# A change to a kernel

A Trainium2 kernel in raw Bass. Each change is traced through the code before it is run; then its result is given, and at the end why.

## The inputs

From the reference program:

~~~python
kernel_name = 'mk_decoder_postln_d1_seqx_r4_3c8a14'
~~~

The reference program's inputs, by name, type and shape:

~~~text
x: float32 [16, 128, 256]
ctx_1024: float32 [16, 128, 256]
L0_attn_wq: float32 [16, 256, 16]
L0_attn_bq: float32 [16, 1, 16]
L0_attn_wk: float32 [16, 256, 16]
L0_attn_bk: float32 [16, 1, 16]
L0_attn_wv: float32 [16, 256, 16]
L0_attn_bv: float32 [16, 1, 16]
L0_attn_wo: float32 [256, 256]
L0_attn_bo: float32 [256]
L0_xattn_w: float32 [256]
L0_xattn_u: float32 [256]
L0_ffn_Wg: float32 [8, 256]
L0_ffn_W1: float32 [8, 256, 1024]
L0_ffn_b1: float32 [8, 1024]
L0_ffn_W2: float32 [8, 1024, 256]
L0_ffn_b2: float32 [8, 256]
~~~

## The kernel

This version passes the check below. Parts that the changes do not touch are left out, as marked.

~~~python
import itertools
from contextlib import ExitStack
import concourse.bass as bass
from concourse import mybir
F32 = mybir.dt.float32
F32R = mybir.dt.float32r
F16 = mybir.dt.float16
BF16 = mybir.dt.bfloat16
ALU = mybir.AluOpType
ACT = mybir.ActivationFunctionType
AX_X = mybir.AxisListType.X
P = 128
EPS = 1e-5
def decoder_layer(nc, x, ctx_in, wq, wk, wv, wo, cols, bv, bo, wg, w1, b1, w2, b2, out):
    B, S, D = x.shape
    E, _, F = w1.shape
    H = 16
    DH = D // H
    C = D // P
    HC = H // C
    HQ = HC // 2
    FC = F // P
    G = FC // 2
    PAIR = 2
    NPAIR = B // PAIR
    TOK = PAIR * S
    BOTH = 2 * TOK
    VW = DH + 1
    TWO = 2 * DH
    QUADS = PAIR * C * 2
    UNITS = PAIR * C
    PW = C * F // G
    assert S == P and C == 2 and DH == 16 and BOTH == 512 and NPAIR * PAIR == B
    assert len(JOIN) == NPAIR
    VISITS = JOIN[-1] + E
    KEPT = range(E, JOIN[-2] + E)
    def active(n):
        return [p for p in range(NPAIR) if JOIN[p] <= n < JOIN[p] + E]
    def ring(n):
        return sorted(active(n), key=lambda p: p % 3)
    def units(n):
        return FC if len(active(n)) == 2 else G
    def plan():
        ups = [(n, u) for n in range(VISITS) for u in range(units(n))]
        lines, downs = [[] for _ in range(VISITS)], 0
        for g, (n, u) in enumerate(ups):
            lines[n].append(("U", n, u))
            while downs + LAG + (ups[downs][1] == 0) <= g:
                lines[n].append(("D",) + ups[downs])
                downs += 1
        return lines[:-1] + [lines[-1] + [("D",) + unit for unit in ups[downs:]]]
    ITEMS = plan()
    LINE = [item for line in ITEMS for item in line]
    LAST_DOWN = [max(i for i, (kind, m, _) in enumerate(LINE) if kind == "D" and m == n) for n in range(VISITS)]
    def table(n):
        if n == 0:
            return FREE_FIRST
        return FREE[len(active(n - 1)) - 1][len(active(n)) - 1]
    def splits(n, k):
        return [(n + d, i, q) for d, i, q in table(n).get(k, []) if n + d < VISITS and n + d not in KEPT]
    def loads(n, k):
        return [(n + d, i, q) for d, i, q in table(n).get(k, []) if n + d in KEPT]
    def up_before(i):
        return [LINE[i - 1][1:]] if i > 0 and LINE[i - 1][0] == "U" else []
    def ended(i):
        return [(n, [p for p in range(NPAIR) if n == JOIN[p] + E - 1]) for n in range(VISITS - 1) if LAST_DOWN[n] == i]
    FIRST_UNIT = list(itertools.accumulate((units(n) for n in range(VISITS)), initial=0))
    FIRST_ITEM = list(itertools.accumulate((len(line) for line in ITEMS), initial=0))
    PIECES = FIRST_PIECES + [piece for n in range(VISITS) for k in range(len(ITEMS[n])) for piece in splits(n, k)]
    EVACUATED = list(itertools.accumulate((PAIR * len(active(n)) for n in range(VISITS)), initial=0))
    def last_reader(n, q):
        return FIRST_UNIT[n] + (q + 1) * (units(n) // G) - 1
    def places(p):
        if p == 0:
            return {}
        if p <= len(EARLY):
            return EARLY[p - 1]
        return {s: FIRST_ITEM[JOIN[p]] + at for s, at in STEADY.items()}
    AT = [places(p) for p in range(NPAIR)]
    def steps(item):
        return [(p, s) for p in range(NPAIR) for s, at in AT[p].items() if at == item]
    with ExitStack() as ctx:
        def sb(name, shape, dt=F32):
            return ctx.enter_context(nc.sbuf_tensor(name, shape, dt))
        def sem(name):
            return ctx.enter_context(nc.semaphore(name))
# ... lines 87 to 124 left out
        neg_max = sb("neg_max", [P, QUADS, HQ])
        probs = sb("probs", [P, 2, 2, HQ, S])
# ... lines 127 to 172 left out
        up_two = ctx.enter_context(nc.psum_tensor("up_ps", [P, 2, BOTH], F32))
        down_two = ctx.enter_context(nc.psum_tensor("down_ps", [P, 2, 512], F32))
        bank_two = [ctx.enter_context(nc.psum_tensor(f"bank{i}", [P, 2, 512], F32)) for i in range(2)]
        up_ps = [up_two[:, i] for i in range(2)]
        down_ps = [down_two[:, i] for i in range(2)]
        bank = [bank_two[i // 2][:, i % 2] for i in range(4)]
        def piece(w, i, q):
            if i == 0:
                return w[:].rearrange("p (c f) -> p c f", c=C)[:, :, q * F // G:(q + 1) * F // G]
            return w[:].rearrange("p (c d) -> p c d", c=FC)[:, q * FC // G:(q + 1) * FC // G, :]
        w_parts = nc.dram_tensor("w_parts", [E, 2, 2, G, P, PW], F32, kind="Internal").ap()
        def by_piece(t, i):
            return t.rearrange("p (c f) -> p c f", c=C if i == 0 else FC // G)
        def raw(m, i):
            return w_raw[:, m % RAW].rearrange("p (c f) -> p c f", c=C if i == 0 else FC // G)
        def turn_of(n):
            return n if n < E else n - len(KEPT)
        def sequence(n, i, q):
            return PIECES.index((n, i, q))
        def by_chunk(t):
            return t.rearrange("p (c n) -> p c n", c=C)
        def by_head(t):
            return t.rearrange("p (h t) -> p h t", h=HQ)
        def by_tile(t):
            return t.rearrange("p (j d) -> p j d", j=PAIR)
        def by_cjt(t):
            return t.rearrange("p (c j t) -> p c j t", c=C, j=PAIR)
# ... lines 200 to 221 left out
        v_step = sem("v_step")
        scores_ps = sem("scores_ps")
        max_ready = sem("max_ready")
        shifted = sem("shifted")
        probs_ready = sem("probs_ready")
        pt_ps = sem("pt_ps")
        pt_hi_ready = sem("pt_hi_ready")
        pt_ready = sem("pt_ready")
# ... lines 230 to 280 left out
        kept_loaded = [[sem(f"kept_loaded{i}_{q}") for q in range(G)] for i in range(2)]
        up_done = sem("up_done")
        gelu_done = sem("gelu_done")
        h_hi_ready = sem("h_hi_ready")
        h_ready = sem("h_ready")
        down_done = sem("down_done")
        added = sem("added")
        CONSTS = 10
        def first(p):
            return p == 0
        def second(p):
            return p == 1
        def head_banks(p):
            if second(p):
                return down_ps[0], down_ps[1], down_ps[0], up_ps[0]
            return bank[0 if first(p) else 3], bank[2], bank[1], bank[3]
        def logits_bank(b):
            return bank[0] if first(b) else bank[2]
        def gate_banks(b):
            return (down_ps[1], down_ps[1]) if first(b) else (bank[1], bank[3]) if second(b) else (bank[0], bank[0])
        def score_banks(p, u):
            if first(p) and u == 1:
                return up_two, down_two
            if second(p) and u < 2:
                return bank_two[1], down_two
            return bank_two
        def by_tile_head(t, half=0):
            return t[:, :, half * 2 * S:(half + 1) * 2 * S].rearrange("p b (a t) -> p b a t", a=2)
        def half(p, u):
            return 0 if first(p) else u % 2
        def turned(p, u):
            return (up_ps, down_ps, bank[2:4], up_ps)[u] if first(p) else bank[2:4] if u % 2 == 0 else bank[0:2]
        def value_bank(p, u):
            return bank[u % 2] if first(p) else bank[2 - 2 * (u % 2)]
        def values_by_head(t):
            return t[:].rearrange("p j (h e) -> p j h e", h=H)
        block = ctx.enter_context(nc.Block())
        @block.sync
        def _(sp):
            def load_x(p):
                sp.wait_ge(xt_ps, p)
                sp.wait_ge(x_bo_ready, p)
                sp.dma_start(x_in[:], x[PAIR * p:PAIR * (p + 1)].rearrange("j s d -> s j d")).then_inc(x_loaded, 16)
            def load_ctx(p):
                sp.wait_ge(ctx_t_ps, p)
                sp.dma_start(ctx_sb[:], ctx_in[PAIR * p:PAIR * (p + 1)].rearrange("j s d -> s j d")).then_inc(ctx_loaded, 16)
            def load_piece(m):
                if m >= len(PIECES):
                    return
                n, i, q = PIECES[m]
                if m >= RAW:
                    before, which, part = PIECES[m - RAW]
                    sp.wait_ge((w1_ready, w2_ready)[which], G * turn_of(before) + part + 1)
                if i == 0:
                    src = w1[n % E].rearrange("(c p) f -> p c f", p=P)[:, :, q * F // G:(q + 1) * F // G]
                else:
                    src = w2[n % E].rearrange("(c p) d -> p c d", p=P)[:, q * FC // G:(q + 1) * FC // G, :]
                sp.dma_start(raw(m, i), src).then_inc(raw_loaded[m % RAW], 16)
            def keep(n, i, q):
                sp.wait_ge((w1_ready, w2_ready)[i], G * n + q + 1)
                for part, t in enumerate(((w1_hi, w1_lo), (w2_hi, w2_lo))[i]):
                    sp.dma_start(by_piece(w_parts[n, i, part, q], i), piece(t, i, q).bitcast(F32)).then_inc(kept[i][q], 16)
            def load_kept(n, i, q):
                sp.wait_ge(kept[i][q], 16 * 2 * E)
                sp.wait_ge((up_done, down_done)[i], last_reader(n - 1, q) + 1)
                for part, t in enumerate(((w1_hi, w1_lo), (w2_hi, w2_lo))[i]):
                    sp.dma_start(piece(t, i, q).bitcast(F32), by_piece(w_parts[n % E, i, part, q], i)).then_inc(kept_loaded[i][q], 16)
            def store(p):
                sp.wait_ge(out_ready, p + 1)
                sp.dma_start(out[PAIR * p:PAIR * (p + 1)].rearrange("j s d -> s j d"), acc[:, p % 2]).then_inc(stored, 16)
# ... lines 351 to 375 left out
            for n in range(VISITS):
                for k in range(len(ITEMS[n])):
# ... lines 378 to 384 left out
                    for p, s in steps(FIRST_ITEM[n] + k):
                        if s == QK and p > 1 and p + 1 < NPAIR:
                            load_x(p + 1)
                        if s == WO and p + 1 < NPAIR:
                            load_ctx(p + 1)
                    for _, left in ended(FIRST_ITEM[n] + k - STORE_AFTER):
# ... lines 391 to 395 left out
        def _(pe):
            def product(ps, hi, lo, rhs_hi, rhs_lo, first=True, last=True):
                nc.tensor.matmul(ps, hi, rhs_hi, start=first, stop=False)
                nc.tensor.matmul(ps, hi, rhs_lo, start=False, stop=False)
                return nc.tensor.matmul(ps, lo, rhs_hi, start=False, stop=last)
            def project(ps, which, c):
                for kc in range(C):
                    cols = slice(c * P, (c + 1) * P)
                    mm = product(ps, proj_hi[:, which, kc, cols], proj_lo[:, which, kc, cols],
                                 xt_hi[:, kc, :], xt_lo[:, kc, :], kc == 0, kc == C - 1)
                return mm
            def project_rows(ps, which, j, rows_hi, rows_lo):
                for kc in range(C):
                    rows = slice(j * S, (j + 1) * S)
                    mm = product(ps, rows_hi[:, kc, rows], rows_lo[:, kc, rows],
                                 proj_hi[:, which, kc, :], proj_lo[:, which, kc, :], kc == 0, kc == C - 1)
                return mm
            def turn(dst, src):
                for c in range(C):
                    for j in range(PAIR):
                        mm = nc.tensor.transpose(dst[:, c, j * S:(j + 1) * S], src[:, j, c * P:(c + 1) * P], ident[:])
                return mm
            def scores(p, u):
                c, j = divmod(u, PAIR)
                rows = slice(j * S, (j + 1) * S)
                if j == 0:
                    pe.wait_ge(kd_ready, C * p + c + 1)
                if u == 2 and not first(p):
                    pe.wait_ge(att_ready, UNITS * p + 2)
                    if second(p - 1):
                        pe.wait_ge(x2_biased, p)
                if u >= 2 and first(p):
                    pe.wait_ge(shifted, (0, 0, 2, 6)[u])
                for last, (q, k) in enumerate(((q_hi, 0), (q_hi, 1), (q_lo, 0))):
                    for r in range(HC // 2):
                        at = slice(r * TWO, (r + 1) * TWO)
                        mm = nc.tensor.matmul(by_tile_head(score_banks(p, u)[r // 2], half(p, u))[:, r % 2], q[at, c, rows],
                                              kd[at, k, c, :, rows], start=last == 0, stop=last == 2)
                        if last == 2 and r % 2:
                            mm.then_inc(scores_ps, 1)
            def turn_probs(p, u):
                if u % 2 == 0:
                    pe.wait_ge(shifted, QUADS * p + 2 * u + 4)
                if second(p) and u == 1:
                    pe.wait_ge(route_step, 1)
                for i in range(2):
                    g = 2 * u + i
                    pe.wait_ge(probs_ready, QUADS * p + (g + 1))
                    for h in range(HQ):
                        mm = nc.tensor.transpose(by_head(turned(p, u)[i])[:, h, :], probs[:, u % 2, i, h, :], ident[:])
                    mm.then_inc(pt_ps, 1)
            def weigh_values(p, u):
                c, j = divmod(u, PAIR)
                if u == 0:
                    pe.wait_ge(v_step, 5 * (p + 1))
                if first(p) and u < 2:
                    pe.wait_ge(shifted, QUADS)
                if first(p) and u >= 2:
                    pe.wait_ge(att_ready, u - 1)
                for i in range(2):
                    pe.wait_ge(pt_ready, QUADS * p + (2 * u + i + 1))
                    for h in range(HQ):
                        slot = i * HQ + h
                        ps = value_bank(p, u)[:, slot * 3 * VW:(slot + 1) * 3 * VW]
                        head = c * HC + i * HQ + h
                        hi, lo = pt_hi[:, u % 2, i, h, :], pt_lo[:, u % 2, i, h, :]
                        nc.tensor.matmul(ps, hi, v_cat[:, j, head, :], start=True, stop=False, skip_group_check=True)
                        mm = nc.tensor.matmul(ps[:, 0:2 * VW], lo, v_cat[:, j, head, 0:2 * VW], start=False, stop=True,
                                              skip_group_check=True)
                    mm.then_inc(pv_ps, 1)
            def attend(p, s):
                x_ps, k_bank, q_bank, v_bank = head_banks(p)
                if s == X:
                    pe.wait_ge(x_loaded, 16 * (p + 1))
                    turn(by_chunk(x_ps), x_in).then_inc(xt_ps, 1)
                if s == QK:
                    if first(p):
                        pe.wait_ge(proj_ready, 2)
                    if p > 1:
                        pe.wait_ge(ctx_t_ready, p)
                    if p > 2:
                        pe.wait_ge(route_step, 5 * (p - 1) + 1)
                    pe.wait_ge(xt_ready, p + 1)
                    project(by_chunk(k_bank)[:, 0, :], 1, 0)
                    project(by_chunk(k_bank)[:, 1, :], 1, 1).then_inc(k_ps, 1)
                    project(by_chunk(q_bank)[:, 0, :], 0, 0)
                    project(by_chunk(q_bank)[:, 1, :], 0, 1).then_inc(q_ps, 1)
                if s == V:
                    if first(p):
                        pe.wait_ge(proj_ready, 4)
                    project_rows(by_tile(v_bank)[:, 0, :], 2, 0, xt_hi, xt_lo)
                    project_rows(by_tile(v_bank)[:, 1, :], 2, 1, xt_hi, xt_lo).then_inc(v_ps, 1)
                if s == SCORES[0]:
                    pe.wait_ge(q_ready, p + 1)
                    pe.wait_ge(v_step, 5 * p + 1)
                    if p > 1:
                        pe.wait_ge(route_step, 5 * (p - 1) + 1)
                    if p > 2:
                        pe.wait_ge(x2_biased, p)
                for u in range(UNITS):
                    if s == SCORES[u]:
                        scores(p, u)
                    if s == TURN[u]:
                        turn_probs(p, u)
                    if s == VALUES[u]:
                        weigh_values(p, u)
                if s == ATT:
                    pe.wait_ge(att_ready, UNITS * (p + 1))
                    turn(by_chunk(bank[2]), att).then_inc(att_t_ps, 1)
                if s == WO:
                    pe.wait_ge(att_t_ready, p + 1)
                    project_rows(by_tile(bank[3])[:, 0, :], 3, 0, att_hi, att_lo)
                    project_rows(by_tile(bank[3])[:, 1, :], 3, 1, att_hi, att_lo).then_inc(wo_ps, 1)
                if s == CTX:
                    pe.wait_ge(ctx_loaded, 16 * (p + 1))
                    turn(by_chunk(bank[1]), ctx_sb).then_inc(ctx_t_ps, 1)
                if s == Y1:
                    pe.wait_ge(y1_ready, p + 1)
                    turn(by_chunk(bank[0]), y1).then_inc(y1t_ps, 1)
                if s == BACK:
                    pe.wait_ge(mix_ready, p + 1)
                    for j in range(PAIR):
                        for c in range(C):
                            mm = nc.tensor.transpose(by_tile(bank[0])[:, j, c * P:(c + 1) * P], mix[:, c, j, :], ident[:])
                    mm.then_inc(x2_ps, 1)
            def route(b, part):
                if part == 0:
# ... lines 523 to 525 left out
                    for c in range(C):
                        for t in range(PAIR):
                            mm = nc.tensor.transpose(bank[c][:, t * S:(t + 1) * S], x2_all[:, b % 2, t, c * P:(c + 1) * P], ident[:])
                        mm.then_inc(x2t_ps, 1)
                if part == 1:
                    if first(b):
                        pe.wait_ge(dve_setup, DVE_SETUP)
                    if b < 2:
# ... lines 534 to 557 left out
            def tokens(t, kc, n):
                at = [p % 3 for p in ring(n)]
                if len(at) == 1:
                    return t[:, kc, at[0], :]
                return t[:, kc, at[0]:at[1] + 1:at[1] - at[0], :]
            def weights(n, i, q):
                if n in KEPT:
                    pe.wait_ge(kept_loaded[i][q], 16 * 2 * (n - E + 1))
                else:
                    pe.wait_ge((w1_ready, w2_ready)[i], G * turn_of(n) + q + 1)
            def up(n, u):
                unit = FIRST_UNIT[n] + u
                if u == 0:
# ... lines 571 to 573 left out
                    if n == 0:
                        pe.wait_ge(v_step, 5 + 1)
                weights(n, 0, u * G // units(n))
                if unit >= 2:
# ... lines 578 to 590 left out
            def down(n, u):
# ... lines 592 to 595 left out
                for k in range(2 // pairs):
                    c = u if pairs == 2 else 2 * u + k
                    for a in range(pairs):
                        if c == 0 and n > 0 and a < len(active(n - 1)):
                            pe.wait_ge(added, EVACUATED[n - 1] + PAIR * (a + 1))
                        for j in range(PAIR):
# ... lines 602 to 605 left out
                            nc.tensor.matmul(ps, hi, w2l[:, c, :], start=False, stop=False, skip_group_check=True)
                            mm = nc.tensor.matmul(ps, lo, w2h[:, c, :], start=False, stop=c == FC - 1 and j == PAIR - 1,
                                                  skip_group_check=True)
                mm.then_inc(down_done, 1)
            pe.wait_ge(masks_made, MASKS)
            for p, s in FIRST_ORDER:
                attend(p, s)
                if s in ROUTE:
                    route(p, ROUTE.index(s))
            for n in range(VISITS):
                for k, (kind, visit, u) in enumerate(ITEMS[n]):
                    if kind == "U":
                        up(visit, u)
                    else:
                        down(visit, u)
                    for part in FIRST_ROUTE.get(FIRST_ITEM[n] + k, []):
                        route(0, part)
                    for p, s in steps(FIRST_ITEM[n] + k):
                        attend(p, s)
                        if s in ROUTE:
                            route(p, ROUTE.index(s))
        @block.scalar
        def _(act):
            def attend(p, s):
                x_ps, k_bank, q_bank, _ = head_banks(p)
                if s == X:
                    act.wait_ge(xt_ps, p + 1)
                    nc.scalar.activation(xt_hi[:], by_chunk(x_ps), ACT.Copy).then_inc(xt_hi_ready, 1)
                if s == K_COPY:
                    act.wait_ge(k_ps, p + 1)
                    for dst in (k_both[:, 0], k_hi):
                        for c in range(C):
                            a = nc.scalar.activation(dst[:, c, :], by_chunk(k_bank)[:, c, :], ACT.Identity,
                                                     bias=bqk[:, 1, c:c + 1])
                    a.then_inc(k_hi_ready, 1)
                if s == Q_COPY:
                    act.wait_ge(q_ps, p + 1)
                    for dst in (q_all, q_hi):
                        for c in range(C):
                            a = nc.scalar.activation(dst[:, c, :], by_chunk(q_bank)[:, c, :], ACT.Identity,
                                                     bias=bq_scaled[:, c:c + 1], scale=DH ** -0.5)
                    a.then_inc(q_hi_ready, 1)
                for u in range(UNITS):
                    if s == EXPS[u]:
                        for i in range(2):
                            act.wait_ge(shifted, QUADS * p + (2 * u + i + 1))
                            nc.scalar.activation(probs[:, u % 2, i], probs[:, u % 2, i], ACT.Exp).then_inc(probs_ready, 1)
                    if s == TURN[u]:
                        for i in range(2):
                            g = 2 * u + i
                            act.wait_ge(pt_ps, QUADS * p + (g + 1))
                            if u > 1:
                                act.wait_ge(pv_ps, QUADS * p + (g - 3))
                            nc.scalar.activation(pt_hi[:, u % 2, i], by_head(turned(p, u)[i]), ACT.Copy).then_inc(pt_hi_ready, 1)
                if s == ATT:
                    act.wait_ge(att_t_ps, p + 1)
                    nc.scalar.activation(att_hi[:], by_chunk(bank[2]), ACT.Copy).then_inc(att_hi_ready, 1)
                if s == CTX:
                    act.wait_ge(ctx_t_ps, p + 1)
                    nc.scalar.activation(ctx_t[:], by_cjt(bank[1]), ACT.Copy).then_inc(ctx_t_ready, 1)
                if s == XEXP:
                    act.wait_ge(y1t_ps, p + 1)
                    k = by_cjt(bank[0])
                    nc.scalar.activation(inc_b[:, :, :, 2:S], k[:, :, :, 1:S - 1], ACT.Exp, scale=-1.0).then_inc(exp_minus_ready, 1)
                    nc.scalar.activation(exp_k[:], k, ACT.Exp).then_inc(exp_k_ready, 1)
                    for c in range(C):
                        nc.scalar.activation(exp_uk[:, c], k[:, c], ACT.Exp, bias=wu[:, 1, c:c + 1])
                    a = nc.scalar.activation(y1t[:], k, ACT.Copy)
                    a.then_inc(exps_ready, 1)
            def route(b, part):
                if part == 0:
                    for c in range(C):
                        act.wait_ge(x2t_ps, C * b + (c + 1))
                        nc.scalar.activation(x2t_hi[:, c, b % 3, :], bank[c][:, 0:TOK], ACT.Copy).then_inc(x2t_hi_ready, 1)
                if part == 3:
                    act.wait_ge(route_step, 5 * b + 3)
                    nc.scalar.activation(route_exps[:], logits[:], ACT.Exp).then_inc(route_exp, 1)
                if part == 4:
                    act.wait_ge(gate_t_ps, b + 1)
                    nc.scalar.activation(gate_t[:], gate_banks(b)[0][0:3 * E, 0:TOK], ACT.Copy).then_inc(gate_t_ready, 1)
            def hidden_hi(n, u):
                unit = FIRST_UNIT[n] + u
                act.wait_ge(gelu_done, unit + 1)
                if unit >= HALF:
                    act.wait_ge(down_done, unit - HALF + 1)
                nc.scalar.activation(h_hi[:, unit % HALF, :], h_all[:, unit % HALL, :], ACT.Copy).then_inc(h_hi_ready, 1)
            def hidden(n, u):
                unit, e = FIRST_UNIT[n] + u, n % E
                act.wait_ge(up_done, unit + 1)
                if unit >= HALL:
                    act.wait_ge(h_ready, unit - HALL + 1)
                for k in range(FC // units(n)):
                    col, wide = e * FC + u * FC // units(n) + k, BOTH * units(n) // FC
                    a = nc.scalar.activation(h_all[:, unit % HALL, k * wide:(k + 1) * wide],
                                             up_ps[unit % 2][:, k * wide:(k + 1) * wide],
                                             ACT.Gelu_apprx_tanh, bias=b1_all[:, col:col + 1])
                a.then_inc(gelu_done, 1)
            def split_hi(n, i, q):
                m = sequence(n, i, q)
                act.wait_ge(raw_loaded[m % RAW], 16 * (m // RAW + 1))
                if i == 1 and n > 0:
                    act.wait_ge(down_done, last_reader(n - 1, q) + 1)
                if 0 < n < E:
                    act.wait_ge(kept[i][q], 16 * 2 * n)
                nc.scalar.activation(piece((w1_hi, w2_hi)[i], i, q), raw(m, i), ACT.Copy)\
                    .then_inc((w1_hi_ready, w2_hi_ready)[i], 1)
            def split_projection(i):
                nc.scalar.activation(proj_hi[:, i], projections[:, i], ACT.Copy).then_inc(proj_hi_ready, 1)
            attend(0, X)
            for i in range(4):
                act.wait_ge(proj_loaded[i // 2], 16 * 2)
                split_projection(i)
            act.wait_ge(consts_loaded, 16 * CONSTS)
            nc.scalar.activation(bq_scaled[:], bqk[:, 0, :], ACT.Copy, scale=DH ** -0.5).then_inc(act_setup, 1)
            nc.scalar.activation(b2_hi[:], b2_raw[:], ACT.Copy).then_inc(act_setup, 1)
            nc.scalar.activation(wg_both[:, :, 0, :], wg_raw[:], ACT.Copy).then_inc(act_setup, 1)
            act.wait_ge(act_setup, 3)
            for p, s in FIRST_ORDER[1:]:
                attend(p, s)
                if first(p) and s == V:
                    nc.scalar.activation(decay[:, 0, :], wu[:, 0, :], ACT.Exp, scale=-1.0)
                    nc.scalar.activation(decay[:, 1, :], wu[:, 0, :], ACT.Exp).then_inc(decay_ready, 1)
                for i, q in FIRST_SPLIT.get((p, s), []):
                    split_hi(0, i, q)
# ... lines 730 to 746 left out
        def _(dve):
            def low(dst, src, hi):
                return nc.vector.tensor_tensor(dst, src, hi.bitcast(F32), ALU.subtract)
            def moments_of(src, which, step, base):
                tiles = len(src)
                for j in range(tiles):
                    i = nc.vector.bn_stats(stats[:, j, :], src[j])
                i.then_inc(step, 1)
                dve.wait_ge(step, 2 * base + 1)
                nc.vector.tensor_copy(spare[:, which:which + 1], stats[:, 0, 1:2])
                for j in range(tiles):
                    i = nc.vector.bn_aggr(moments[:, which, j, :], stats[:, j, :])
                i.then_inc(step, 1)
            def norm(src, dst, which, rstd_done, base):
                dve.wait_ge(rstd_done, base + 1)
                for j in range(len(src)):
                    i = nc.vector.tensor_scalar(dst[j], src[j], moments[:, which, j, 0:1], rstd[:, which, j:j + 1],
                                                ALU.subtract, ALU.mult)
                return i
            def diagonal(p, c):
                if c == 0:
                    dve.wait_ge(k_rest_ready, p + 1)
                for a in range(2):
                    i = nc.vector.tensor_scalar(kd[:, :, c, a, :], k_both[:, :, c, :], parity[:, a:a + 1], None, ALU.mult)
                i.then_inc(kd_ready, 1)
            def scan(i, state, inc):
                for c in range(C):
                    for j in range(PAIR):
                        o = nc.vector.tensor_tensor_scan(state[:, c, j, :], decay_row[:, i, c, :], inc[:, c, j, :],
                                                         0.0, ALU.mult, ALU.add)
                return o
            def attend(p, s):
                x_ps, _, _, v_bank = head_banks(p)
                if s == X_LOW:
                    dve.wait_ge(xt_hi_ready, p + 1)
                    low(xt_lo[:], by_chunk(x_ps), xt_hi[:]).then_inc(xt_ready, 1)
                if s == K_LOW:
                    dve.wait_ge(k_hi_ready, p + 1)
                    low(k_both[:, 1], k_both[:, 0], k_hi[:]).then_inc(k_rest_ready, 1)
                if s == Q_LOW:
                    dve.wait_ge(q_hi_ready, p + 1)
                    low(q_lo[:], q_all[:], q_hi[:]).then_inc(q_ready, 1)
                for c in range(C):
                    if s == DIAGONAL[c]:
                        diagonal(p, c)
                if s == V_ADD:
                    dve.wait_ge(v_ps, p + 1)
                    for j in range(PAIR):
                        i = nc.vector.tensor_tensor(v_all[:, j], by_tile(v_bank)[:, j], bv_all[:], ALU.add)
                    i.then_inc(v_step, 1)
                for u in range(UNITS):
                    c, j = divmod(u, PAIR)
                    if s == SHIFT[u]:
                        for i in range(2):
                            g = 2 * u + i
                            dve.wait_ge(scores_ps, QUADS * p + (g + 1 if first(p) else 4 * (u // 2) + 4))
                            nc.vector.tensor_reduce(neg_max[:, g, :].rearrange("p (b a) -> p b a", b=2),
                                                    by_tile_head(score_banks(p, u)[i], half(p, u)), AX_X, ALU.max, negate=True).then_inc(max_ready, 1)
                        for i in range(2):
                            g = 2 * u + i
                            dve.wait_ge(max_ready, QUADS * p + (g + 1))
                            if u >= 2:
                                dve.wait_ge(pt_ps, QUADS * p + (g - 3))
                            nc.vector.tensor_tensor(probs[:, u % 2, i].rearrange("p (b a) t -> p b a t", b=2),
                                                    by_tile_head(score_banks(p, u)[i], half(p, u)),
                                                    neg_max[:, g, :].rearrange("p (b a o) -> p b a o", b=2, o=1).to_broadcast([P, 2, 2, S]),
                                                    ALU.add).then_inc(shifted, 1)
                    if s == TURN[u]:
                        for i in range(2):
                            g = 2 * u + i
                            dve.wait_ge(pt_hi_ready, QUADS * p + (g + 1))
                            nc.vector.tensor_tensor(pt_lo[:, u % 2, i], by_head(turned(p, u)[i]), pt_hi[:, u % 2, i], ALU.subtract)\
                                .then_inc(pt_ready, 1)
                    if s == VALUES[u]:
                        dve.wait_ge(pv_ps, QUADS * p + (2 * u + 2))
                        parts = value_bank(p, u)[:, 0:HC * 3 * VW].rearrange("p (h k e) -> p h e k", h=HC, k=3)
                        rows = pv_sum[:, u % 2]
# ... lines 824 to 827 left out
                        nc.vector.tensor_tensor(att[:, j, c * P:(c + 1) * P].rearrange("p (h e) -> p h e", h=HC), rows[:, :, 0:DH],
                                                inv_sum[:, u, :].rearrange("p (h a) -> p h a", a=1).to_broadcast([P, HC, DH]),
                                                ALU.mult).then_inc(att_ready, 1)
                if s == ATT:
                    dve.wait_ge(att_hi_ready, p + 1)
                    low(att_lo[:], by_chunk(bank[2]), att_hi[:]).then_inc(att_t_ready, 1)
                if s == WO:
                    dve.wait_ge(wo_ps, p + 1)
                    dve.wait_ge(x_bo_ready, p + 1)
                    nc.vector.tensor_tensor(y1[:], by_tile(bank[3]), x_bo[:], ALU.add).then_inc(y1_sum, 1)
                    dve.wait_ge(y1_sum, p + 1)
                    moments_of([y1[:, j] for j in range(PAIR)], 0, ln1_step, p)
# ... lines 840 to 871 left out
                if s == NORM2:
                    norm([by_tile(bank[0])[:, j] for j in range(PAIR)], [x2_all[:, p % 2, j] for j in range(PAIR)], 1, ln2_rstd, p).then_inc(x2_ready, 1)
            def over_experts(v):
                return v[:].rearrange("p (t a) -> p t a", a=1).to_broadcast([P, PAIR, E])
            def route(b, part):
                if part == 0:
                    for c in range(C):
                        dve.wait_ge(x2t_hi_ready, C * b + (c + 1))
                        low(x2t_lo[:, c, b % 3, :], bank[c][:, 0:TOK], x2t_hi[:, c, b % 3, :]).then_inc(x2t_ready, 1)
                if part == 2:
                    dve.wait_ge(logits_ps, b + 1)
# ... lines 883 to 905 left out
            def hidden_lo(n, u):
                unit = FIRST_UNIT[n] + u
                dve.wait_ge(h_hi_ready, unit + 1)
                low(h_lo[:, unit % HALF, :], h_all[:, unit % HALL, :], h_hi[:, unit % HALF, :]).then_inc(h_ready, 1)
            def add_expert(n):
                dve.wait_ge(down_done, FIRST_UNIT[n + 1])
                for a, p in enumerate(ring(n)):
                    if n == JOIN[p]:
                        dve.wait_ge(x2_biased, p + 1)
                        if p >= 2:
                            dve.wait_ge(stored, 16 * (p - 1))
                    for t in range(PAIR):
                        nc.vector.scalar_tensor_tensor(out=acc[:, p % 2, t, :], in0=by_tile(down_ps[a])[:, t, :],
                                                       scalar=gate[:, p % 3, t, n % E:n % E + 1],
                                                       in1=x2_all[:, p % 2, t, :] if n == JOIN[p] else acc[:, p % 2, t, :],
                                                       op0=ALU.mult, op1=ALU.add).then_inc(added, 1)
            def split_lo(n, i, q):
                m = sequence(n, i, q)
                dve.wait_ge((w1_hi_ready, w2_hi_ready)[i], G * turn_of(n) + q + 1)
                low(piece((w1_lo, w2_lo)[i], i, q), raw(m, i), piece((w1_hi, w2_hi)[i], i, q))\
                    .then_inc((w1_ready, w2_ready)[i], 1)
            def finish(p, part):
                tiles = [acc[:, p % 2, t] for t in range(PAIR)]
                if part == 0:
                    dve.wait_ge(added, EVACUATED[JOIN[p] + E])
                    moments_of(tiles, 2, ln3_step, p)
                else:
                    norm(tiles, tiles, 2, ln3_rstd, p).then_inc(out_ready, 1)
            def split_projection(i):
                dve.wait_ge(proj_hi_ready, i + 1)
                low(proj_lo[:, i], projections[:, i], proj_hi[:, i]).then_inc(proj_ready, 1)
            nc.vector.memset(inc_a[:, :, :, 0:2], 0.0)
            nc.vector.memset(inc_b[:, :, :, 0:2], 0.0)
            nc.vector.memset(v_hi[:, :, :, DH:VW], 1.0)
            nc.vector.memset(v_mid[:, :, :, DH:VW], 0.0)
            nc.vector.memset(v_lo[:, :, :, DH:VW], 0.0)
            nc.vector.memset(ones[:], 1.0).then_inc(dve_setup, 1)
            dve.wait_ge(dve_setup, 1)
            nc.vector.tensor_tensor_scan(ramp[:], ones[:], ones[:], 0.0, ALU.mult, ALU.add).then_inc(dve_setup, 1)
            dve.wait_ge(dve_setup, 2)
            nc.vector.tensor_scalar(ramp[:], ramp[:], -2.0, 0.0, ALU.add, ALU.max)
            attend(0, X_LOW)
            for i in range(4):
                split_projection(i)
            dve.wait_ge(masks_made, MASKS)
            nc.vector.tensor_reduce(parity[:], head_mask[:].rearrange("p (g a) -> p a g", a=2), AX_X, ALU.add).then_inc(parity_ready, 1)
            dve.wait_ge(parity_ready, 1)
            for p, s in FIRST_ORDER[2:]:
                attend(p, s)
                if first(p) and s == ATT:
                    dve.wait_ge(act_setup, 3)
                    dve.wait_ge(masks_made, MASKS + 2)
                    low(wg_both[:, :, 1, :], wg_raw[:], wg_both[:, :, 0, :])
                    nc.vector.tensor_scalar(b2_raw[:], b2_raw[:], third[:, 0:1], None, ALU.mult)
                    nc.vector.tensor_scalar(third[:, 1:2], third[:, 0:1], -2.0, 1.0, ALU.mult, ALU.add).then_inc(dve_setup, 1)
                    dve.wait_ge(dve_setup, DVE_SETUP - 2)
                    nc.vector.scalar_tensor_tensor(out=b2_all[:], in0=b2_hi[:].bitcast(F32), scalar=third[:, 1:2], in1=b2_raw[:],
                                                   op0=ALU.mult, op1=ALU.add).then_inc(dve_setup, 1)
                if first(p) and s == ATT:
                    dve.wait_ge(decay_ready, 1)
                    for i in range(2):
                        for c in range(C):
                            a = nc.vector.tensor_scalar(decay_row[:, i, c, :], ones[:], decay[:, i, c:c + 1], None, ALU.mult)
                    a.then_inc(dve_setup, 1)
                    dve.wait_ge(dve_setup, DVE_SETUP)
                if s in ROUTE:
                    route(p, ROUTE.index(s))
            for n in range(VISITS):
                for k in range(len(ITEMS[n])):
# ... lines 975 to 982 left out
                    for p, s in steps(FIRST_ITEM[n] + k):
                        attend(p, s)
                        if s in ROUTE:
                            route(p, ROUTE.index(s))
                    for visit, i, q in splits(n, k):
                        split_lo(visit, i, q)
# ... lines 989 to 995 left out
        def _(pool):
            def root(which, tiles, step, eps_done, rstd_done, base):
                pool.wait_ge(step, 2 * base + 2)
                nc.gpsimd.tensor_tensor(var_eps[:, which, 0:tiles], moments[:, which, 0:tiles, 1], eps_row[:, 0:tiles],
                                        ALU.add).then_inc(eps_done, 1)
                pool.wait_ge(eps_done, base + 1)
                nc.gpsimd.tensor_tensor(rstd[:, which, 0:tiles], var_eps[:, which, 0:tiles], power[:, 0:tiles],
                                        ALU.pow).then_inc(rstd_done, 1)
            def attend(p, s):
                if s == X_BIAS:
                    pool.wait_ge(x_loaded, 16 * (p + 1))
                    if not first(p):
                        pool.wait_ge(y1_sum, p)
                    for j in range(PAIR):
                        i = nc.gpsimd.tensor_tensor(x_bo[:, j], x_in[:, j], bo_all[:], ALU.add)
                    i.then_inc(x_bo_ready, 1)
                if s == WO:
                    root(0, PAIR, ln1_step, ln1_eps, ln1_rstd, p)
                if s == V_SPLIT:
                    if second(p):
                        pool.wait_ge(x2t_ready, C)
                    pool.wait_ge(v_step, 5 * p + 1)
                    nc.gpsimd.tensor_copy(v_hi[:, :, :, 0:DH], values_by_head(v_all)).then_inc(v_step, 1)
                    pool.wait_ge(v_step, 5 * p + 2)
                    nc.gpsimd.tensor_tensor(values_by_head(v_all), values_by_head(v_all), v_hi[:, :, :, 0:DH], ALU.subtract).then_inc(v_step, 1)
                    pool.wait_ge(v_step, 5 * p + 3)
                    nc.gpsimd.tensor_copy(v_mid[:, :, :, 0:DH], values_by_head(v_all)).then_inc(v_step, 1)
                    pool.wait_ge(v_step, 5 * p + 4)
                    nc.gpsimd.tensor_tensor(v_lo[:, :, :, 0:DH], values_by_head(v_all), v_mid[:, :, :, 0:DH], ALU.subtract).then_inc(v_step, 1)
                if s == BACK:
                    root(1, PAIR, ln2_step, ln2_eps, ln2_rstd, p)
            def split_lo(n, i, q):
                m = sequence(n, i, q)
                pool.wait_ge((w1_hi_ready, w2_hi_ready)[i], G * n + q + 1)
                nc.gpsimd.tensor_tensor(piece((w1_lo, w2_lo)[i], i, q), raw(m, i), piece((w1_hi, w2_hi)[i], i, q).bitcast(F32),
                                        ALU.subtract).then_inc((w1_ready, w2_ready)[i], 1)
            def finish(b):
                root(2, PAIR, ln3_step, ln3_eps, ln3_rstd, b)
# ... lines 1034 to 1061 left out
            finish(NPAIR - 1)
(X, X_LOW, X_BIAS, QK, K_COPY, Q_COPY, K_LOW, Q_LOW, DIAG_0, DIAG_1, V, V_ADD, V_SPLIT,
 S_0, S_1, S_2, S_3, M_0, M_1, M_2, M_3, E_0, E_1, E_2, E_3, T_0, T_1, T_2, T_3, W_0, W_1, W_2, W_3,
 ATT, CTX, WO, NORM1, Y1, XEXP, REC_0, REC_1, REC_2, REC_3, BACK, NORM2,
 R_TURN, R_LOGITS, R_MAX, R_GATE, R_GATE_T, R_BIAS) = range(51)
DIAGONAL = (DIAG_0, DIAG_1)
SCORES, SHIFT = (S_0, S_1, S_2, S_3), (M_0, M_1, M_2, M_3)
EXPS, TURN, VALUES = (E_0, E_1, E_2, E_3), (T_0, T_1, T_2, T_3), (W_0, W_1, W_2, W_3)
RECUR = (REC_0, REC_1, REC_2, REC_3)
ROUTE = (R_TURN, R_LOGITS, R_MAX, R_GATE, R_GATE_T, R_BIAS)
JOIN = (0, 5, 9, 13, 17, 21, 25, 29)
STEADY = {X: -66, X_LOW: -65, X_BIAS: -65, QK: -63, K_COPY: -63, Q_COPY: -63, K_LOW: -62, DIAG_0: -62, Q_LOW: -61, V: -60,
          V_ADD: -59, V_SPLIT: -58, S_0: -57, M_0: -57, S_1: -57, M_1: -57, DIAG_1: -53, E_0: -52, E_1: -52, T_0: -49, T_1: -48, W_0: -45, W_1: -43,
          S_2: -41, M_2: -41, S_3: -41, M_3: -41, E_2: -36, E_3: -36, T_2: -33, T_3: -32, W_2: -29, W_3: -27,
          ATT: -24, CTX: -23, WO: -21, NORM1: -19, Y1: -18, XEXP: -18, REC_0: -18, REC_1: -16, REC_2: -14, REC_3: -13,
          BACK: -9, NORM2: -7, R_TURN: -5, R_LOGITS: -3, R_MAX: -2, R_GATE: 0, R_GATE_T: 3, R_BIAS: 5}
EARLY = [
    {T_0: 1, T_1: 1, W_0: 4, W_1: 5, S_2: 8, M_2: 8, S_3: 8, M_3: 8, E_2: 11, E_3: 11, T_2: 14, T_3: 15, W_2: 17, W_3: 18, ATT: 20, CTX: 20,
     WO: 22, NORM1: 24, Y1: 25, XEXP: 25, REC_0: 25, REC_1: 26, REC_2: 28, REC_3: 28, BACK: 31, NORM2: 31, R_TURN: 33,
     R_LOGITS: 34, R_MAX: 35, R_GATE: 41, R_GATE_T: 50, R_BIAS: 51},
    {X: 26, X_LOW: 27, X_BIAS: 27, QK: 29, K_COPY: 29, Q_COPY: 29, K_LOW: 30, DIAG_0: 32, Q_LOW: 32, V: 32, V_ADD: 34, V_SPLIT: 35,
     S_0: 37, M_0: 37, S_1: 37, M_1: 37, DIAG_1: 40, E_0: 41, E_1: 41, T_0: 44, T_1: 45, W_0: 48, W_1: 49, S_2: 53, M_2: 53, S_3: 53, M_3: 53, E_2: 57, E_3: 57,
     T_2: 60, T_3: 61, W_2: 64, W_3: 65, ATT: 68, CTX: 69, WO: 71, NORM1: 73, Y1: 76, XEXP: 76, REC_0: 76, REC_1: 77, REC_2: 79,
     REC_3: 80, BACK: 84, NORM2: 85, R_TURN: 87, R_LOGITS: 89, R_MAX: 90, R_GATE: 91, R_GATE_T: 95, R_BIAS: 97}]
LAG = 3
HALL, HALF, RAW = 3, 4, 12
NORM3_AFTER, STORE_AFTER = 3, 5
FIRST_PIECES = [(0, 0, 0), (0, 0, 1), (0, 0, 2), (0, 0, 3), (0, 1, 0), (0, 1, 1), (0, 1, 2)]
FREE_FIRST = {0: [(0, 1, 3)], 1: [(1, 0, 0)], 2: [(1, 0, 1)], 3: [(1, 0, 2)]}
FREE = [[{0: [(0, 0, 3)], 1: [(1, 0, 0)], 2: [(0, 1, 0)], 3: [(0, 1, 1)], 4: [(1, 0, 1)], 5: [(0, 1, 2)], 6: [(1, 0, 2)],
          7: [(0, 1, 3)]},
         {0: [(0, 0, 3)], 2: [(0, 1, 0)], 3: [(0, 1, 1)], 4: [(1, 0, 0)], 5: [(0, 1, 2)], 7: [(0, 1, 3)], 8: [(1, 0, 1)],
          11: [(1, 1, 0)], 12: [(1, 0, 2)], 15: [(1, 1, 1)], 16: [(1, 0, 3)]}],
        [{1: [(1, 0, 0)], 2: [(0, 1, 2)], 3: [(1, 0, 1)], 5: [(1, 0, 2)], 6: [(0, 1, 3)]},
         {2: [(0, 1, 2)], 3: [(1, 0, 0)], 6: [(0, 1, 3)], 7: [(1, 0, 1)], 10: [(1, 1, 0)], 11: [(1, 0, 2)], 14: [(1, 1, 1)],
          15: [(1, 0, 3)]}]]
FIRST_ORDER = ([(0, s) for s in (X, X_LOW, X_BIAS, QK, K_COPY, Q_COPY, K_LOW, Q_LOW, DIAG_0, DIAG_1, V, V_ADD, V_SPLIT,
                                 S_0, M_0, S_1, M_1, S_2, M_2, E_0, E_1, T_0, E_2, S_3, M_3, T_1, W_0, E_3, T_2, W_1, T_3, W_2)]
               + [(1, X), (0, W_3), (1, X_LOW), (0, ATT), (0, CTX), (0, WO), (1, QK), (1, K_COPY), (0, NORM1), (1, K_LOW), (0, Y1),
                  (1, DIAG_0), (0, XEXP), (1, Q_COPY), (1, V), (0, REC_0), (0, REC_1), (0, REC_2), (0, REC_3), (1, V_ADD),
                  (0, BACK), (1, Q_LOW), (0, NORM2), (1, DIAG_1), (1, S_0), (1, S_1), (0, R_TURN), (1, M_0), (1, M_1), (1, X_BIAS), (1, V_SPLIT),
                  (1, E_0), (1, E_1), (0, R_MAX), (0, R_GATE)])
FIRST_ROUTE = {0: [1], 6: [4], 8: [5]}
FIRST_SPLIT = {(0, E_1): [(0, 0), (0, 1)], (0, T_1): [(0, 2), (0, 3)], (0, E_3): [(1, 0), (1, 1), (1, 2)]}
MASKS = 6
DVE_SETUP = 5
def kernel(**inputs):
    import numpy as _np
    import concourse.bacc as _bacc
    from concourse.bass_utils import run_bass_kernel_spmd as _run
    a = {k.replace("L0_", ""): _np.asarray(v) for k, v in inputs.items()}
    D = a["x"].shape[2]
    E, F = a["ffn_b1"].shape
    by_in = lambda w: w.transpose(1, 0, 2).reshape(D, D)
    laid = {
        "x": a["x"], "ctx": a["ctx_1024"],
        "wq": by_in(a["attn_wq"]), "wk": by_in(a["attn_wk"]), "wv": by_in(a["attn_wv"]), "wo": a["attn_wo"].T,
        "cols": _np.stack([a[k].reshape(D // 128, 128).T for k in ("attn_bq", "attn_bk", "xattn_w", "xattn_u")], axis=1),
        "bv": a["attn_bv"].reshape(D), "bo": a["attn_bo"],
        "wg": a["ffn_Wg"].T.reshape(D // 128, 128, E),
        "w1": a["ffn_W1"],
        "b1": a["ffn_b1"].reshape(E, F // 128, 128).transpose(2, 0, 1).reshape(128, E * F // 128),
        "w2": a["ffn_W2"], "b2": a["ffn_b2"],
    }
    nc = _bacc.Bacc("TRN2", target_bir_lowering=False, num_devices=1)
    arrays, args = {}, []
    for name, v in laid.items():
        arrays[f"in_{name}_dram"] = _np.ascontiguousarray(v)
        args.append(nc.dram_tensor(f"in_{name}_dram", v.shape, mybir.dt.from_np(v.dtype), kind="ExternalInput").ap())
    out = nc.dram_tensor("out_dram", a["x"].shape, F32, kind="ExternalOutput").ap()
    decoder_layer(nc, *args, out)
    return _run(nc, [arrays], core_ids=[0]).results[0]["out_dram"]
~~~

## The check

Each version is built for the chip and then run in the instruction-level simulator with its race detector on. The run must end, and the outputs must be finite and agree with the reference within bounds. A version can fail by a data race, a semaphore race, a deadlock, NaN or inf, wrong values, a read of memory that it has not written, or a refusal by the build. The simulator fills memory that was never written with NaN and refuses most reads of bytes that still belong to an earlier tile.

## Change 1, to the kernel above

~~~diff
--- before.py
+++ after.py
@@ -293,7 +293,9 @@
         def head_banks(p):
             if second(p):
                 return down_ps[0], down_ps[1], down_ps[0], up_ps[0]
-            return bank[0 if first(p) else 3], bank[2], bank[1], bank[3]
+            if first(p):
+                return bank[0], bank[2], bank[1], up_ps[0]
+            return bank[3], bank[2], bank[1], bank[3]
         def logits_bank(b):
             return bank[0] if first(b) else bank[2]
         def gate_banks(b):
@@ -307,9 +309,9 @@
         def by_tile_head(t, half=0):
             return t[:, :, half * 2 * S:(half + 1) * 2 * S].rearrange("p b (a t) -> p b a t", a=2)
         def half(p, u):
-            return 0 if first(p) else u % 2
+            return u // 3 if first(p) else u % 2
         def turned(p, u):
-            return (up_ps, down_ps, bank[2:4], up_ps)[u] if first(p) else bank[2:4] if u % 2 == 0 else bank[0:2]
+            return (down_ps, up_ps)[u % 2] if first(p) else bank[2:4] if u % 2 == 0 else bank[0:2]
         def value_bank(p, u):
             return bank[u % 2] if first(p) else bank[2 - 2 * (u % 2)]
         def values_by_head(t):
@@ -424,8 +426,10 @@
                     pe.wait_ge(att_ready, UNITS * p + 2)
                     if second(p - 1):
                         pe.wait_ge(x2_biased, p)
-                if u >= 2 and first(p):
-                    pe.wait_ge(shifted, (0, 0, 2, 6)[u])
+                if first(p) and u == 1:
+                    pe.wait_ge(v_step, 1)
+                if first(p) and u == 2:
+                    pe.wait_ge(probs_ready, 2)
                 for last, (q, k) in enumerate(((q_hi, 0), (q_hi, 1), (q_lo, 0))):
                     for r in range(HC // 2):
                         at = slice(r * TWO, (r + 1) * TWO)
@@ -434,8 +438,12 @@
                         if last == 2 and r % 2:
                             mm.then_inc(scores_ps, 1)
             def turn_probs(p, u):
-                if u % 2 == 0:
-                    pe.wait_ge(shifted, QUADS * p + 2 * u + 4)
+                if first(p) and u == 0:
+                    pe.wait_ge(probs_ready, 4)
+                if first(p) and u >= 2:
+                    pe.wait_ge(pt_ready, 2 * (u - 1))
+                if not first(p) and u % 2 == 0:
+                    pe.wait_ge(shifted, QUADS * (p - 1) + 2 * u + 4)
                 if second(p) and u == 1:
                     pe.wait_ge(route_step, 1)
                 for i in range(2):
@@ -449,7 +457,7 @@
                 if u == 0:
                     pe.wait_ge(v_step, 5 * (p + 1))
                 if first(p) and u < 2:
-                    pe.wait_ge(shifted, QUADS)
+                    pe.wait_ge(probs_ready, QUADS)
                 if first(p) and u >= 2:
                     pe.wait_ge(att_ready, u - 1)
                 for i in range(2):
@@ -487,7 +495,8 @@
                     project_rows(by_tile(v_bank)[:, 1, :], 2, 1, xt_hi, xt_lo).then_inc(v_ps, 1)
                 if s == SCORES[0]:
                     pe.wait_ge(q_ready, p + 1)
-                    pe.wait_ge(v_step, 5 * p + 1)
+                    if not first(p):
+                        pe.wait_ge(v_step, 5 * p + 1)
                     if p > 1:
                         pe.wait_ge(route_step, 5 * (p - 1) + 1)
                     if p > 2:
@@ -646,9 +655,19 @@
                                                      bias=bq_scaled[:, c:c + 1], scale=DH ** -0.5)
                     a.then_inc(q_hi_ready, 1)
                 for u in range(UNITS):
-                    if s == EXPS[u]:
+                    if s == EXPS[u] and first(p):
                         for i in range(2):
-                            act.wait_ge(shifted, QUADS * p + (2 * u + i + 1))
+                            g = 2 * u + i
+                            act.wait_ge(max_ready, g + 1)
+                            if u >= 2:
+                                act.wait_ge(pt_ps, g - 3)
+                            for h in range(HQ):
+                                a = nc.scalar.activation(probs[:, u % 2, i, h, :], by_tile_head(score_banks(p, u)[i], half(p, u))[:, h // 2, h % 2],
+                                                         ACT.Exp, bias=neg_max[:, g, h:h + 1])
+                            a.then_inc(probs_ready, 1)
+                    if s == EXPS[u] and not first(p):
+                        for i in range(2):
+                            act.wait_ge(shifted, QUADS * (p - 1) + (2 * u + i + 1))
                             nc.scalar.activation(probs[:, u % 2, i], probs[:, u % 2, i], ACT.Exp).then_inc(probs_ready, 1)
                     if s == TURN[u]:
                         for i in range(2):
@@ -799,10 +818,10 @@
                     if s == SHIFT[u]:
                         for i in range(2):
                             g = 2 * u + i
-                            dve.wait_ge(scores_ps, QUADS * p + (g + 1 if first(p) else 4 * (u // 2) + 4))
+                            dve.wait_ge(scores_ps, QUADS * p + (g + 1 if first(p) and u < 2 else 4 * (u // 2) + 4))
                             nc.vector.tensor_reduce(neg_max[:, g, :].rearrange("p (b a) -> p b a", b=2),
                                                     by_tile_head(score_banks(p, u)[i], half(p, u)), AX_X, ALU.max, negate=True).then_inc(max_ready, 1)
-                        for i in range(2):
+                        for i in range(0 if first(p) else 2):
                             g = 2 * u + i
                             dve.wait_ge(max_ready, QUADS * p + (g + 1))
                             if u >= 2:
@@ -950,7 +969,7 @@
             dve.wait_ge(masks_made, MASKS)
             nc.vector.tensor_reduce(parity[:], head_mask[:].rearrange("p (g a) -> p a g", a=2), AX_X, ALU.add).then_inc(parity_ready, 1)
             dve.wait_ge(parity_ready, 1)
-            for p, s in FIRST_ORDER[2:]:
+            for p, s in FIRST_DVE:
                 attend(p, s)
                 if first(p) and s == ATT:
                     dve.wait_ge(act_setup, 3)
@@ -1095,14 +1114,16 @@
         [{1: [(1, 0, 0)], 2: [(0, 1, 2)], 3: [(1, 0, 1)], 5: [(1, 0, 2)], 6: [(0, 1, 3)]},
          {2: [(0, 1, 2)], 3: [(1, 0, 0)], 6: [(0, 1, 3)], 7: [(1, 0, 1)], 10: [(1, 1, 0)], 11: [(1, 0, 2)], 14: [(1, 1, 1)],
           15: [(1, 0, 3)]}]]
-FIRST_ORDER = ([(0, s) for s in (X, X_LOW, X_BIAS, QK, K_COPY, Q_COPY, K_LOW, Q_LOW, DIAG_0, DIAG_1, V, V_ADD, V_SPLIT,
-                                 S_0, M_0, S_1, M_1, S_2, M_2, E_0, E_1, T_0, E_2, S_3, M_3, T_1, W_0, E_3, T_2, W_1, T_3, W_2)]
+FIRST_ORDER = ([(0, s) for s in (X, X_LOW, X_BIAS, QK, K_COPY, Q_COPY, V, V_SPLIT, S_0, S_1, E_0, E_1, S_2, S_3, T_0, E_2, T_1, E_3,
+                                 T_2, W_0, T_3, W_1, W_2)]
                + [(1, X), (0, W_3), (1, X_LOW), (0, ATT), (0, CTX), (0, WO), (1, QK), (1, K_COPY), (0, NORM1), (1, K_LOW), (0, Y1),
                   (1, DIAG_0), (0, XEXP), (1, Q_COPY), (1, V), (0, REC_0), (0, REC_1), (0, REC_2), (0, REC_3), (1, V_ADD),
                   (0, BACK), (1, Q_LOW), (0, NORM2), (1, DIAG_1), (1, S_0), (1, S_1), (0, R_TURN), (1, M_0), (1, M_1), (1, X_BIAS), (1, V_SPLIT),
                   (1, E_0), (1, E_1), (0, R_MAX), (0, R_GATE)])
+FIRST_DVE = ([(0, s) for s in (K_LOW, DIAG_0, Q_LOW, V_ADD, M_0, M_1, DIAG_1, M_2, M_3, T_0, T_1, W_0, T_2, W_1, T_3, W_2)]
+             + FIRST_ORDER[FIRST_ORDER.index((1, X)):])
 FIRST_ROUTE = {0: [1], 6: [4], 8: [5]}
-FIRST_SPLIT = {(0, E_1): [(0, 0), (0, 1)], (0, T_1): [(0, 2), (0, 3)], (0, E_3): [(1, 0), (1, 1), (1, 2)]}
+FIRST_SPLIT = {(0, V): [(0, 0), (0, 1), (0, 2)], (0, ATT): [(0, 3), (1, 0), (1, 1), (1, 2)]}
 MASKS = 6
 DVE_SETUP = 5
 def kernel(**inputs):
~~~

### Trace

1. The diff, hunk by hunk.
- `head_banks(0)`: the v bank moves from `bank[3]` to `up_ps[0]`.
- `half(0, u)` becomes `u // 3`, so u=3 uses columns 256:512. `turned(0, u)` becomes `down_ps` for even u, `up_ps` for odd u.
- `scores`: for pair 0, u=1 waits `v_step` 1 and u=2 waits `probs_ready` 2; the `shifted` waits go.
- `turn_probs`: pair 0 waits `probs_ready` 4 at u=0 and `pt_ready` 2(u-1) at u>=2. Others wait `shifted` with base `QUADS * (p - 1)`.
- `weigh_values`: `shifted` 8 becomes `probs_ready` 8. At SCORES[0] the `v_step` wait is dropped for pair 0.
- ACT: pair 0 exponentiates from PSUM with bias `neg_max`, four heads per g. The others rebase `shifted`.
- DVE: pair 0 skips the subtraction loop, and M_2/M_3 wait `scores_ps` 8. A new list `FIRST_DVE` orders it.
- `FIRST_ORDER` and `FIRST_SPLIT` are re-keyed.

2. Counts of `shifted`. Pair 0 now gives none and pair p>=1 gives 8, so before pair p there are 8(p-1). For p=1, ACT waits 1..8 and PE waits 4 and 8; both agree. `max_ready` still gets 8 from pair 0, and `probs_ready` 4*2=8, so the pair 1 bases of 8 stand. Part of PE's and ACT's code is left out; no printed wait keeps the old base.

3. Operands of the new activation. `by_tile_head` gives p, b, a, t with b the bank. PE's r writes `[:, r % 2]`, two heads in one bank. `neg_max` is laid (b a), and the activation takes b=`h // 2`, a=`h % 2`, bias `neg_max[:, g, h:h+1]`. Head order matches. Input is [P,128] in PSUM, bias a [P,1] fp32 in SBUF, output SBUF: legal for ScalarE, and Exp(score - max) equals the old result.

4. Does S_0 overwrite anything unread? It writes banks 0 to 3, columns 0:256. x in bank 0 was read by ACT then X_LOW (`xt_ready`, waited in QK). k in bank 2 is covered by `kd_ready` 1 through K_LOW, q in bank 1 by `q_ready` 1. Bank 3 no longer holds v, which is why the `v_step` wait could move.

5. S_1 writes `up_two`, including v in `up_ps[0]`. `pe.wait_ge(v_step, 1)` is reached only when V_ADD's second add completes. DVE runs K_LOW, DIAG_0, Q_LOW, V_ADD before M_0, so there is no cycle. `bv_all` is still read after Q_LOW, behind ACT's `consts_loaded`.

6. S_2 writes bank_two, columns 0:256, over S_0's scores. `probs_ready` 2 means E_0 read both halves, and E_0 had waited `max_ready` 1 and 2, so M_0 is finished too. It also waits `kd_ready` 2 from DIAG_1, which DVE reaches after M_1; M_1 needs only S_1. S_3 writes columns 256:512 of the same banks; DVE waits for 8, so no DVE read meets this PE write. `first_mm` clears bits of a bank but not data, and the column 0:256 group is complete by then.

7. Do E_2 and M_3 meet in a bank? DVE runs M_2 i=0 (banks 0,1), M_2 i=1 (banks 2,3), M_3 i=0 (banks 0,1, upper half), M_3 i=1. ACT's E_2 i=0 waits `max_ready` 5 and `pt_ps` 1, then reads banks 0,1, lower half. Nothing makes it wait for `max_ready` 7. T_0 follows S_3 on PE and needs only `probs_ready` 4, so `pt_ps` 1 can come during M_2 or M_3. Reads by two engines in one bank × quadrant can overlap. The Trainium skill, in the PSUM page, says ScalarE-read with VectorE-read collides on silicon. The bytes are disjoint and neither side writes, so no data order is missing; whether the check's detector counts two reads as a bank conflict is not settled by any printed line. It stays open as the main risk.

8. probs reuse: E_2 i=0 overwrites `probs[:,0,0]` read by T_0 i=0, guarded by `pt_ps` 1; g=5,6,7 wait 2,3,4. First writes E_0 and E_1 have no reader before them.

9. T_0 writes `down_ps`, T_1 `up_ps`, over S_1's scores. `probs_ready` 4 covers E_1 i=0 (up) and i=1 (down), and M_1 through `max_ready`. T_2 overwrites `down_ps` after `pt_ready` 2 (DVE's T_0 low part, itself after ACT's copy); T_3 overwrites `up_ps` after `pt_ready` 4. Both closed.

10. W_0 writes `bank[0]`, W_1 `bank[1]`. `probs_ready` 8 is E_3 i=1, which followed `max_ready` 8, so all score reads are done. W_2 waits `att_ready` 1, W_3 waits 2.

11. Deadlock by queues. PE: S_0 S_1 S_2 S_3 T_0 T_1 T_2 W_0 T_3 W_1 W_2. ACT: E_0 E_1 T_0 E_2 T_1 E_3 T_2 T_3. DVE: M_2 M_3 T_0 T_1 W_0 T_2 W_1 T_3 W_2. PE T_2 needs E_2 and DVE T_0. W_0 needs E_3, whose `pt_ps` 3,4 come from T_1. ACT T_2 needs `pv_ps` 1,2 from W_0. PE T_3 needs `pt_ready` 4 from DVE T_1, ahead of DVE W_0. ACT T_3 needs `pv_ps` 3,4 from W_1. PE W_2 needs DVE's W_0 and T_2. Every arrow points backwards.

12. Next pair. (1,X) writes `down_ps[0]` and (1,QK) `down_ps[1]`, last holding T_2; PE's W_2 waited `pt_ready` 5 and 6. (1,V) writes `up_ps[0]` from T_3; W_3 waited 7 and 8. Pair 1's M_0 overwrites `neg_max`, whose ACT reads are behind `probs_ready`, T_3 and `pt_hi_ready`.

13. Lists. `FIRST_DVE` omits X_LOW, called earlier, and has every other DVE stage of pair 0 once before the (1,X) tail, which adds W_3, ATT and the rest. V and ATT keys exist in `FIRST_ORDER`, so all seven pieces are split on ACT in the same order. Pieces 0 to 6 are below RAW=12 and carry no slot wait. Three are now needed before E_0; their DMAs need no result of E_0 in the printed lines. Pool's use of the table is left out.

14. Weighing: data, counts and queue order all close. The riskiest new access is E_2's PSUM read; its data is closed by `act.wait_ge(max_ready, g + 1)`, while the shared bank with M_3's read stays open. If the detector counts reads against reads, that is the first failure, as a bank conflict. Since both only read and no bytes are shared, a pass is the likelier forecast.

Verdict before the run: it passes the check (chance of passing: 63 in 100).

### Result

The version failed with a data race.

~~~text
PsumBankConflict: PSUM bank conflict (core 0): Activation READ(bank0) and the earlier DVE READ(bank0) both use PSUM bank 4, partitions 0-31, and nothing orders them: the earlier instruction is DVE instruction #29 and engine Activation is only synchronized with DVE instructions through #27.
Prior Instruction I-11860 : DVE TensorReduce wait:S[scores_ps]>=8 out=[dt.float32@neg_max_set+24:[[32, 128], [1, 4]]] in=[dt.float32@bank0_set+256:[[1024, 128], [512, 2], [128, 2], [1, 128]]] op=AluOpType.max axis=AxisListType.X negate=True  update:S[max_ready]++1
Current Instruction I-9437 : ACT Activation wait:S[pt_ps]>=1 out=[dt.float32@probs_set:[[2048, 128], [1, 128]]] in=[dt.float32@bank0_set:[[1024, 128], [1, 128]], dt.float32@neg_max_set+16:[[32, 128], [1, 1]], 1, 0] func=ActivationFunctionType.Exp 
~~~

## Trying a fix

Step 7 found it: DVE #29 is M_3 i=0 (`neg_max_set+24`, g=6, upper half), while E_2's `max_ready` 5 covers only #27. The wait needs M_3's read of the same banks too: `max_ready` 7 for g=4, 8 for its twin g=5.

~~~diff
--- before.py
+++ after.py
@@ -659,5 +659,5 @@
                         for i in range(2):
                             g = 2 * u + i
-                            act.wait_ge(max_ready, g + 1)
+                            act.wait_ge(max_ready, g + (3 if u == 2 else 1))
                             if u >= 2:
                                 act.wait_ge(pt_ps, g - 3)
~~~

E_2 now follows M_3's read of its bank pair: 7 covers i=0, 8 covers i=1. M_3 needs only S_3's `scores_ps` 8, and S_3 precedes T_0 on PE, so no wait cycle arises. E_0 and E_1 share no bank with a later maximum before PE's guarded writes. E_3 keeps 7 and 8. The remaining risk is a fault in the left-out Pool and ACT lines after the reordered lists, which the early stop would have hidden. Chance of passing: 80 in 100.

The patched version passed the check.

The run confirms that the new waits order E_2 behind M_3 and that the whole kernel then ends with agreeing outputs; the patched version was not run on a chip. The patch cures the fault. It gives up the overlap of E_2's g=4 with the reduces of g=5 and g=6, and of g=5 with those of g=6 and g=7, and keeps the rest of the change. The printed code shows no other place to mend.

## Why change 1 failed

Two engines' accesses to one PSUM bank and the same partitions must be ordered, two reads included; the conflict message states it. In the kernel before the change pair 0's Exp worked on `probs` in SBUF, so ACT never read the scores in PSUM. On a chip, the Trainium skill's PSUM page measures ScalarE-read with VectorE-read on one bank and quadrant as `PSUM_COLLISION` with mostly wrong data, disjoint columns included.

The trace in hindsight. Step 7 found the exact pair and cited the skill's statement that two reads collide. It then leaned on "The bytes are disjoint and neither side writes", and step 14 turned that into a likely pass. That reasoning uses the data-race rule where the bank rule applies, and the bank rule counts two reads in different columns as well. The check as printed does not say whether two reads of one bank count, but the PSUM page's measured collision made a failure the better forecast for an unordered pair already found.

Step 6 is right about S_3: DVE's wait for 8 keeps M_2 and M_3 behind the PE write, and E_2's wait for `max_ready` 5 puts ACT's reads behind it too. The counts in step 2, the queue order in step 11 and the bank hand-overs in steps 9, 10 and 12 hold.

To carry over. When a change lets another engine access a PSUM bank, check that each of its reads and writes is ordered against every other engine's reads and writes of that bank in the same 32-partition quadrants, whichever columns they touch.
